# A change to a kernel

A Trainium2 kernel in raw Bass. Each change is traced through the code before it is run; then its result is given, and at the end why.

## The inputs

From the reference program:

~~~python
kernel_name = 'mk_gnn_preln_d4_gnn_r16_d17c29'
~~~

The reference program's inputs, by name, type and shape:

~~~text
x: float32 [6250, 256]
src: int32 [106250]
dst: int32 [106250]
edge_type_8: int32 [106250]
L0_gnn_Wq: float32 [256, 256]
L0_gnn_bq: float32 [256]
L0_gnn_Wk: float32 [256, 256]
L0_gnn_bk: float32 [256]
L0_gnn_Wv: float32 [256, 256]
L0_gnn_bv: float32 [256]
L1_gnn_W_in: float32 [256, 256]
L1_gnn_b_in: float32 [256]
L1_gnn_W_out: float32 [256, 256]
L1_gnn_b_out: float32 [256]
L1_gnn_W_ih: float32 [768, 512]
L1_gnn_b_ih: float32 [768]
L1_gnn_W_hh: float32 [768, 256]
L1_gnn_b_hh: float32 [768]
L2_gnn_weight: float32 [8, 256, 256]
L2_gnn_sl_w: float32 [256, 256]
L2_gnn_sl_b: float32 [256]
L3_gnn_W: float32 [256, 256]
L3_gnn_att_src: float32 [8, 32]
L3_gnn_att_dst: float32 [8, 32]
L3_gnn_bias: float32 [256]
L3_gnn_gamma: float32 [256]
L3_gnn_beta: float32 [256]
~~~

## The kernel

This version passes the check below. Parts that the changes do not touch are left out, as marked.

~~~python
from contextlib import ExitStack
import numpy as np
import concourse.bass as bass
from concourse import mybir
F32, I32, U8, BF16 = mybir.dt.float32, mybir.dt.int32, mybir.dt.uint8, mybir.dt.bfloat16
ALU, ACT, AX = mybir.AluOpType, mybir.ActivationFunctionType, mybir.AxisListType
DVE = mybir.EngineType.DVE
PE = mybir.EngineType.PE
P = 128
N, D, HEADS, DH, RELS, EDGES = 6250, 256, 8, 32, 8, 106250
TILES = 50
NP = TILES * P
# ... lines 13 to 18 left out
ACCW = D + HEADS
KHW = D + 1
SUMW = ACCW + HEADS
# ... lines 22 to 28 left out
class Chain:
    def __init__(self, sem):
        self.sem, self.base, self.n = sem, 0, 0
# ... lines 32 to 41 left out
    def step(self, ins):
        ins.then_inc(self.sem, 1)
        self.n += 1
        return self.n
    def wait(self, n=None):
        self.eng.wait_ge(self.sem, self.base + (self.n if n is None else n))
    def then(self, ins):
        self.step(ins)
        self.wait()
# ... lines 51 to 53 left out
def build(nc, ctx, a, out):
    def sb(name, shape, dt=F32):
        return ctx.enter_context(nc.sbuf_tensor(name, shape, dt))
    def sem(name):
        return ctx.enter_context(nc.semaphore(name))
# ... lines 59 to 79 left out
    kh3 = kh[:, :].rearrange("p (t f) -> p t f", f=KHW)
# ... lines 81 to 106 left out
    small = sb("small", [P, 64])
# ... lines 108 to 112 left out
    def now(i, p, n=2):
        return n * i + p + n + 1
# ... lines 115 to 120 left out
    weights_sem = sem("weights")
# ... lines 122 to 150 left out
            self.local_i, self.tile1_s = of_i[:, 8 * KEYS:8 * KEYS + SLOTS], of_i[:, 9 * KEYS:9 * KEYS + SLOTS]
            self.back16, self.on16 = (self.keys[1 - SORTED][0:GROUPS, k * KEYS // 2:(k + 1) * KEYS // 2].bitcast(BF16)
                                      .rearrange("p (s e) -> p s e", e=P) for k in range(2))
            self.local_rows_i = of_i[0:GROUPS, 4 * KEYS:5 * KEYS].rearrange("p (s e) -> p s e", e=P)
            self.ends_i = of_i[:, 10 * KEYS:10 * KEYS + SLOTS]
            self.ends_f = of[:, 11 * KEYS:11 * KEYS + SLOTS]
        def upper(self, half, d):
            at = 9 * KEYS + half * KEYS // 2
            return self.of[:, at:at + KEYS // 2].rearrange("p (n d) -> p n d", d=d)
    local_rows = acc[0:GROUPS, 12 * KEYS:12 * KEYS + KEYS // 2].bitcast(BF16).rearrange("p (s e) -> p s e", e=P)
    first, second = SortRoom(acc[:, 0:12 * KEYS]), SortRoom(kh[:, 0:12 * KEYS])
    tcount = wts[:, 0:PROWS * PBLK]
    tile1_pad = wts[0:PROWS, 256:256 + PBLK]
    tile1_pad_i = small[0:PROWS, 16:16 + PBLK].bitcast(I32)
    n_i, rest_i, pad_i = (wts[0:PROWS, 288 + 16 * k:288 + 16 * k + PBLK].bitcast(I32) for k in range(3))
    pad_f = wts[0:PROWS, 336:336 + PBLK]
    part_f = wts[:, 352:353]
    part_i = wts[:, 353:354].bitcast(I32)
    PHASES = LAST_K - FIRST_K
    bit_i = wts[:, 360:360 + PHASES + 1].bitcast(I32)
# ... lines 171 to 177 stand in the diff
    consts = sem("consts")
    v_own = Chain(sem("v_own"))
    mask_ready, mask_used = sem("mask_ready"), sem("mask_used")
    cnt_ready, pads_ps, pads_ready, pads_in = sem("cnt_ready"), sem("pads_ps"), sem("pads_ready"), sem("pads_in")
    cols_ready, cols_turned, upper_kept = sem("cols_ready"), sem("cols_turned"), sem("upper_kept")
    W0 = 3 * D
    place0 = rows[0:3, :, :].rearrange("p r w -> p (r w)")
    bias_rest, bias_cut = place0[:, 0:W0], place0[:, W0:W0 + W0 // 2].bitcast(BF16)
    brow = oht[0:3, :, :, :].rearrange("p h g e -> p (h g e)")[:, 0:W0 // 2].bitcast(BF16)
    ones16 = oht[0:3, :, :, :].rearrange("p h g e -> p (h g e)")[:, W0 // 2:W0 // 2 + P // 2].bitcast(BF16)
    below = small[0:3, 42:44]
    bias_split = sem("bias_split")
    def give(eng, n, *sems):
        for s in sems:
            eng.sem_inc(s, n)
    def kmajor(w, k):
        return w.rearrange("(k p) n -> p k n", p=P)
    scale_q = 1.0 / float(np.sqrt(DH))
    BATCH, XBATCHES = 5, 4
    AHEAD = 14
    IN_MASKS, IN_MERGES = (24, 28, 32, 36, 40, 44), 26
    flat = rows[:, :, :].rearrange("p r w -> p (r w)")
    oh_flat = oh[:, :, :, :].rearrange("p h g e -> p (h g e)")
    w0_rows = wts[:, 512:512 + 2 * W0]
    d_at = [W0 + W0 // 2]
    def dense_place(size, count):
        at = d_at[0]
        d_at[0] += count * size
        assert d_at[0] <= RING * ROW
        return [flat[:, at + k * size:at + (k + 1) * size] for k in range(count)]
    x_batch = dense_place(BATCH * D, XBATCHES - 1) + [oh_flat[:, 0:BATCH * D]]
# ... lines 209 to 215 stand in the diff
    a_ready, b_ready = sem("a_ready"), sem("b_ready")
    qv_ps, key_sb, inverse_made = sem("qv_ps"), sem("key_sb"), sem("inverse_made")
    qv_stored = [*out_a, sem("out_a2")]
    def x_of(t):
        b = t // BATCH
        return x_batch[b % XBATCHES][:, (t % BATCH) * D:(t % BATCH + 1) * D]
    def dense_load(pool, b):
        if b >= XBATCHES:
            pool.wait_ge(norm_ready, BATCH * (b - XBATCHES + 1))
        pool.dma_start(x_batch[b % XBATCHES].rearrange("p (t d) -> p t d", d=D),
                     a["x"][b * BATCH * P:(b + 1) * BATCH * P, :].rearrange("(t p) d -> p t d", p=P)).then_inc(ring[b], 16)
    def dense_store(sp, t):
        sp.wait_ge(b_ready, t + 1)
        sp.dma_start(tile_rows(qv_tab, t), d_qv[t % 3]).then_inc(qv_stored[t % 3], 16)
    def dense_inverse(dve, c, b):
        at = slice(b * BATCH, (b + 1) * BATCH)
        dve.wait_ge(std_ready, b + 1)
        c.then(nc.vector.reciprocal(d_rsd[:, at], d_sd[:, at]))
        nc.vector.tensor_tensor(d_shift[:, at], d_mean[:, at], d_rsd[:, at], ALU.mult).then_inc(inverse_made, 1)
    def dense_scalar(act):
        s = nc.scalar
        def mean(t):
# ... lines 238 to 240 left out
            if t >= 2:
                act.wait_ge(a_ready, t - 1)
            s.activation(junk[t % 2], x_of(t), ACT.Identity, scale=-1.0 / D, accum_out=d_mean[:, t:t + 1]).then_inc(a_ready, 1)
        def variance(t):
            act.wait_ge(a_ready, t + 1)
            if t >= 2:
                act.wait_ge(var_ready, t - 1)
            s.activation(junk[2 + t % 2], x_of(t), ACT.Square, bias=d_mean[:, t:t + 1],
                         accum_out=d_var[:, t:t + 1]).then_inc(var_ready, 1)
            if t % BATCH == BATCH - 1:
                at = slice(t + 1 - BATCH, t + 1)
                act.wait_ge(var_ready, t + 1)
                s.activation(d_sd[:, at], d_var[:, at], ACT.Sqrt, bias=eps, scale=1.0 / D).then_inc(std_ready, 1)
        def normal(t):
            if t % BATCH == 0:
                act.wait_ge(inverse_made, t // BATCH + 1)
            if t >= 3:
                act.wait_ge(turn_ps, t - 2)
            s.activation(d_nb[t % 3], x_of(t), ACT.Identity, bias=d_shift[:, t:t + 1],
                         scale=d_rsd[:, t:t + 1]).then_inc(norm_ready, 1)
        def hidden(t):
# ... lines 262 to 264 left out
            s.activation(d_ht[t % 2], psum[:, 6, 0:D], ACT.Relu).then_inc(ht_ready, 1)
        def keep(t):
# ... lines 267 to 270 left out
            s.copy(heads_of(d_qv[t % 3][:, D:]), by_head(psum[:, 4 + t % 2, D:2 * D])).then_inc(b_ready, 1)
            act.wait_ge(proj_ps, t + 1)
            s.copy(kh3[:, t:t + 1, 0:D].rearrange("p a f -> p (a f)"), psum[:, 7, 0:D]).then_inc(key_sb, 1)
# ... lines 274 to 277 left out
        for t in range(AHEAD - 1):
            variance(t)
        normal(0)
        normal(1)
        hidden(0)
        for t in range(TILES):
            if t + AHEAD < TILES:
                mean(t + AHEAD)
            if t + AHEAD - 1 < TILES:
                variance(t + AHEAD - 1)
            if t + 2 < TILES:
                normal(t + 2)
# ... lines 290 to 293 left out
    def dense_tensor(pe):
        def turn_normal(t):
            pe.wait_ge(norm_ready, t + 1)
# ... lines 297 to 301 left out
        def product(to, t, at, size):
            for k in range(2):
                nc.tensor.matmul(to, d_ht[t % 2][:, k * P:(k + 1) * P], w0_rows[:, k * W0 + at:k * W0 + at + size],
                                 start=k == 0, stop=False)
            return nc.tensor.matmul(to, ones16, brow[:, at:at + size], start=False, stop=True)
        pe.wait_ge(weights_sem, 16)
# ... lines 308 to 310 left out
        for t in range(TILES):
            pe.wait_ge(ht_ready, t + 1)
            if t >= 2:
                pe.wait_ge(b_ready, t - 1)
# ... lines 315 to 324 left out
    def const_sync(sp):
        for to, name in ((first.u_dst, "dst"), (first.u_src, "src"), (first.u_typ, "typ")):
            sp.dma_start(to, a[name].rearrange("p c -> (p c)").rearrange("(r k) -> r k", k=KEYS)).then_inc(loaded, 16)
        sp.dma_start(bias_rest, a["b0"].to_broadcast([3, W0])).then_inc(loaded, 16)
        sp.dma_start(w0_rows.rearrange("p (k n) -> p k n", k=2), kmajor(a["w0"], 2)).then_inc(weights_sem, 16)
        for t in range(TILES):
            dense_store(sp, t)
            if t == 4:
                sp.wait_ge(pads_ready, 1)
                sp.dma_start(first.keys_i[0][EROWS:P, :], first.pads.rearrange("r b j -> r (b j)")).then_inc(pads_in, 16)
        sp.wait_ge(pads_in, 16)
        for b in range(3):
            sp.wait_ge(qv_stored[b], 16 * ((TILES - 1 - b) // 3 + 1))
    def const_gpsimd(pool):
        g = nc.gpsimd
        for b in range(TILES // BATCH, RING):
            pool.dma_start(wts[:, 5400 + 8 * b:5408 + 8 * b], a["x"][0:P, 0:8]).then_inc(ring[b], 16)
        for b in range(2):
            dense_load(pool, b)
        imprecise = dict(allow_small_or_imprecise_dtypes=True)
        g.iota(iota_row[:, :], [[1, P]], base=0, channel_multiplier=0, **imprecise).then_inc(consts, 1)
        g.iota(part_f, [[1, 1]], base=0, channel_multiplier=1, **imprecise).then_inc(consts, 1)
        g.iota(tile1_pad, [[1, PBLK]], base=1, channel_multiplier=PBLK, **imprecise).then_inc(consts, 1)
# ... lines 348 to 353 stand in the diff
        pool.wait_ge(consts, CONSTS - 1)
        g.affine_select(out=ident[:, :], in_=ident[:, :], compare_op=ALU.not_equal, fill=1.0,
                        base=0, pattern=[[-1, P]], channel_multiplier=1).then_inc(consts, 1)
        for b in range(2, XBATCHES):
            dense_load(pool, b)
        split_bias(pool)
        for b in range(XBATCHES, TILES // BATCH):
            dense_load(pool, b)
        for b in range(TILES // BATCH, RING):
            pool.wait_ge(ring[b], landed(-1))
    def split_bias(pool):
        g = nc.gpsimd
        pool.wait_ge(loaded, 64)
        g.memset(ones16, 1.0).then_inc(bias_split, 1)
        g.tensor_scalar(below[:, 0:1], part_f[0:3], 1.0, None, ALU.min).then_inc(bias_split, 1)
        g.tensor_scalar(below[:, 1:2], part_f[0:3], -1.0, 0.0, ALU.add, ALU.max).then_inc(bias_split, 1)
        for k in range(2):
            g.tensor_copy(bias_cut, bias_rest).then_inc(bias_split, 1)
            pool.wait_ge(bias_split, 3 * k + 4)
            g.tensor_scalar(bias_cut, bias_cut, below[:, k:k + 1], None, ALU.mult).then_inc(bias_split, 1)
            pool.wait_ge(bias_split, 3 * k + 5)
            g.tensor_tensor(bias_rest, bias_rest, bias_cut, ALU.subtract).then_inc(bias_split, 1)
# ... lines 376 to 380 left out
    def merge(c, to, of, d, flip=False, hi=None):
        v = nc.vector
        lo, hi = blocks(of, d)[:, :, 0], blocks(of, d)[:, :, 1] if hi is None else hi
        to_lo, to_hi = blocks(to, d)[:, :, 0], blocks(to, d)[:, :, 1]
# ... lines 385 to 389 left out
    def const_vector(dve):
# ... lines 391 to 406 left out
        dve.wait_ge(consts, CONSTS)
# ... lines 408 to 465 left out
    def const_scalar(act):
        act.wait_ge(consts, CONSTS)
# ... lines 468 to 482 left out
    def const_tensor(pe):
        t = nc.tensor
        pe.wait_ge(consts, CONSTS)
# ... lines 486 to 502 left out
        for m in range(PHASES):
            for half, stages in enumerate((1, m + 1)):
                at = (at + stages) % 2
# ... lines 506 to 523 left out
    def reload_sync(sp):
        sp.wait_ge(flags_set, 1)
        for to, of in ((breaks_on, first.on16), (breaks_back, first.back16), (node_rows, local_rows)):
            sp.dma_start(to.rearrange("(g s) e -> g s e", s=GROUP), of).then_inc(flags_out, 16)
# ... lines 528 to 589 left out
            half = slice(b * SLOTS // 2, (b + 1) * SLOTS // 2)
            mm = nc.tensor.matmul(psum[:, 2 + b, 0:SLOTS // 2], last_node, last_slot[:, half], start=True, stop=True)
        mm.then_inc(marks_turned, 1)
    def reload_scalar(act):
        give(act, 2, var_ready, norm_ready, a_ready, b_ready, ht_ready, turn_ps, proj_ps)
        give(act, 2 + TILES - TILES // BATCH, std_ready)
        for p in range(2):
            give(act, 16 * (TILES // 2 + 1), x_in[p])
            give(act, 16 * (TILES // 2 + 1 - ((TILES - 1 - p) // 3 + 1)), out_a[p])
    stage_of(sync=reload_sync, vector=reload_vector, tensor=reload_tensor, scalar=reload_scalar)
    TI = TILES // 2
    place = [0]
    def carve(*shape, part=P, of=flat):
        size = int(np.prod(shape))
        at = place[0]
        place[0] += 2 * size
        assert place[0] <= of.shape[1]
        return [of[0:part, at + p * size:at + (p + 1) * size] for p in range(2)]
    xb, nb, ht = carve(D), carve(D), carve(D)
    stats, mv = carve(6), carve(2)
# ... lines 610 to 615 stand in the diff
        nc.vector.tensor_scalar_add(ve[p], mv[p][:, 1:2], 1e-5).then_inc(var_ready, 1)
    def root(act, i, p):
        act.wait_ge(var_ready, now(i, p))
        nc.scalar.activation(sd[p], ve[p], ACT.Sqrt).then_inc(std_ready, 1)
    def normalise(dve, c, i, p, x):
        dve.wait_ge(std_ready, now(i, p))
        c.then(nc.vector.reciprocal(rsd[p], sd[p]))
        nc.vector.tensor_scalar(nb[p], x[p], mv[p][:, 0:1], rsd[p], ALU.subtract,
                                ALU.mult).then_inc(norm_ready, 1)
    def turn(pe, i, p):
        pe.wait_ge(norm_ready, now(i, p))
        for k in range(2):
            mm = nc.tensor.transpose(psum[:, p, k * P:(k + 1) * P], nb[p][:, k * P:(k + 1) * P], ident[:, :])
        mm.then_inc(turn_ps, 1)
    def turned_relu(act, ip, p):
        act.wait_ge(turn_ps, now(ip, p))
        nc.scalar.activation(ht[p], psum[:, p, 0:D], ACT.Relu).then_inc(ht_ready, 1)
    def project(to, p, w, width, at, size):
        for k in range(2):
            mm = nc.tensor.matmul(to, ht[p][:, k * P:(k + 1) * P], w[:, k * width + at:k * width + at + size],
                                  start=k == 0, stop=k == 1)
        return mm
    def load_weights(sp, *pairs):
        for to, of in pairs:
            sp.dma_start(to, of).then_inc(weights_sem, 16)
# ... lines 641 to 651 left out
    def gather_ahead(pool, m, to, table, index):
        if m >= HELD and m % AT_ONCE == 0:
            pool.wait_ge(agg_done, RING + SLOTS + m - HELD + AT_ONCE)
        nc.gpsimd.indirect_dma_start(to, None, table,
# ... lines 656 to 672 left out
    def one_hots(act, g, s0, local):
        of = oh[:, g % 2]
        act.wait_ge(agg_done, RING + SLOTS + GROUP * (g - 1))
        for s in range(GROUP):
            sq = nc.scalar.activation(of[:, s], iota_row[:, :], ACT.Square, scale=-1.0, bias=local[:, s0 + s:s0 + s + 1])
        sq.then_inc(squares_ready, 1)
        act.wait_ge(squares_ready, g + 1)
        nc.scalar.activation(of, of, ACT.Relu, scale=-1.0, bias=1.0).then_inc(oh_ready, 1)
    def aggregate(pe, j, b, row, banks=(6, 7)):
        pe.wait_ge(acc_done, now(j, b - len(banks), RING))
        nc.tensor.matmul(psum[:, banks[b % len(banks)], 0:row.shape[1]], oh[:, b // GROUP, b % GROUP], row,
                         start=True, stop=True).then_inc(agg_done, 1)
    def accumulate(dve, j, b, place, width, banks=(6, 7), sums=acc):
        dve.wait_ge(agg_done, now(j, b, RING))
        dve.wait_ge(acc_done, now(j, b - 1, RING))
        to = at_place(sums, place, width)
        nc.vector.tensor_tensor(to, to, psum[:, banks[b % len(banks)], 0:width], ALU.add).then_inc(acc_done, 1)
# ... lines 690 to 702 left out
    def accumulate_run(dve, n, base, place, plan, sums=acc):
# ... lines 704 to 706 left out
        to = at_place(sums, place, width)
        nc.vector.tensor_tensor(to, to, slot_bank(n, plan), ALU.add).then_inc(acc_done, 1)
# ... lines 709 to 720 left out
    def dot_attention():
# ... lines 722 to 796 left out
        def on_sync(sp):
            for to, of in ((dl_tab, dl), (last_tab, last)):
                sp.dma_start(to, of).then_inc(flags_out, 16)
            for g in groups:
# ... lines 801 to 806 left out
                if h == 0:
                    if t >= 2:
                        sp.wait_ge(across_ready, nth(t - 2))
                    for to, of in ((on16, breaks_on), (back16, breaks_back)):
                        sp.dma_start(to[t % 2][:, 0:P], of[t * SPAN:(t + 1) * SPAN, :].unsqueeze(0)
# ... lines 812 to 923 left out
        def far_of(act, g):
            act.wait_ge(group_in[g % 2], 16 * (g // 2 + 1))
            nc.scalar.activation(far16[g % 2], far16[g % 2], ACT.Square, bias=minus_part).then_inc(far_ready, 1)
        def near(act, g):
# ... lines 928 to 930 left out
            nc.scalar.activation(oht[:, g % 2], far16[g % 2], ACT.Relu, scale=-1.0, bias=1.0).then_inc(oht_sb, 1)
        def keep_turned(act, g):
# ... lines 933 to 935 left out
            nc.scalar.activation(hot[g % len(hot)].rearrange("p g e -> p (g e)"), ps_turn, ACT.Relu, scale=-1.0,
                                 bias=1.0).then_inc(wide_ready, 1)
# ... lines 938 to 945 left out
        def inherit(act, t):
            act.wait_ge(mark_ready, done(t))
            act.wait_ge(bound_ready, t)
            nc.scalar.activation(inherited[t % 2], by_link(bound[1 - t % 2])[:, :, LINK - 1], ACT.Identity,
                                 bias=first_link[t % 2], scale=-1.0).then_inc(inherit_ready, 1)
        def lower_factor(act, t):
            act.wait_ge(fall_ps, nth(t))
            nc.scalar.activation(alpha[t % 2], ps_fall, ACT.Exp, scale=-1.0).then_inc(alpha_ready, 1)
# ... lines 954 to 1036 left out
        def add(dve, t, s, places):
# ... lines 1038 to 1040 left out
            to = at_place(acc, places[s % GROUP], ACCW)
            nc.vector.tensor_tensor(to, to, psum[:, banks[n % len(banks)], 0:ACCW], ALU.add).then_inc(acc_done, 1)
# ... lines 1043 to 1057 left out
        def on_vector(dve):
# ... lines 1059 to 1070 left out
            c.wait()
            places = places_at(0, 0)
            for t in spans:
# ... lines 1074 to 1079 left out
                c.wait()
# ... lines 1081 to 1134 left out
    def edge_attention():
# ... lines 1136 to 1210 left out
        def on_sync(sp):
            for g in groups:
# ... lines 1213 to 1218 left out
                if h == 0:
                    if t >= 2:
                        sp.wait_ge(across_ready, nth(t - 2))
                    for to, of in ((on16, breaks_on), (back16, breaks_back)):
                        sp.dma_start(to[t % 2][:, 0:P], of[t * SPAN:(t + 1) * SPAN, :].unsqueeze(0)
# ... lines 1224 to 1324 left out
        def far_of(act, g):
            act.wait_ge(node_in[g % 2], IN_DOT + 16 * (g // 2 + 1))
            nc.scalar.activation(far16[g % 2], far16[g % 2], ACT.Square, bias=minus_part).then_inc(far_ready, 1)
        def near(act, g):
# ... lines 1329 to 1331 left out
            nc.scalar.activation(oht16[g % 2], far16[g % 2], ACT.Relu, scale=-1.0, bias=1.0).then_inc(oht_sb, 1)
        def keep_turned(act, g):
# ... lines 1334 to 1336 left out
            nc.scalar.activation(hot[g % len(hot)].rearrange("p g e -> p (g e)"), ps_turn, ACT.Relu, scale=-1.0,
                                 bias=1.0).then_inc(wide_ready, 1)
# ... lines 1339 to 1346 left out
        def inherit(act, t):
            act.wait_ge(mark_ready, done(t))
            act.wait_ge(bound_ready, nth(t - 1))
            nc.scalar.activation(inherited[t % 2], by_link(bound[1 - t % 2])[:, :, LINK - 1], ACT.Identity,
                                 bias=first_link[t % 2], scale=-1.0).then_inc(inherit_ready, 1)
        def lower_factor(act, t):
            act.wait_ge(fall_ps, nth(t))
            nc.scalar.activation(alpha[t % 2], ps_fall, ACT.Exp, scale=-1.0).then_inc(alpha_ready, 1)
# ... lines 1355 to 1428 left out
        def add(dve, t, s, places):
# ... lines 1430 to 1432 left out
            to = at_place(acc, places[s], SUMW)
            nc.vector.tensor_tensor(to, to, psum[:, banks[n % len(banks)], 0:SUMW], ALU.add).then_inc(acc_done, 1)
# ... lines 1435 to 1447 left out
        def on_vector(dve):
# ... lines 1449 to 1458 left out
            for t in spans:
# ... lines 1460 to 1462 left out
                c.wait()
# ... lines 1464 to 1495 left out
                    weigh_values(dve, t + 1, 1)
                for s in range(14, SPAN):
                    add(dve, t, s, places)
                if more:
                    places = acc_places((t + 1) * SPAN, SPAN)
            dve.wait_ge(acc_done, summed(SLOTS - 1))
        stage_of(sync=on_sync, gpsimd=on_gpsimd, tensor=on_tensor, scalar=on_scalar, vector=on_vector)
    dot_attention()
    place[0] = common_end
    x1b = [row for _ in range(2) for row in carve(D)]
    x1_out = rows_out[0:4]
    def uses_of(k, before, buffers=4):
        return (before - 1 - k) // buffers + 1
    def x1_stored(t):
        return 16 * (t // 4 + 1)
    zinv_all = flat[:, 3200:3200 + TILES * HEADS].rearrange("p (t h) -> p t h", h=HEADS)
    def at_tile(t, stages=2):
        return stages * TI + t // 2, t % 2
    def norm_steps(dve, c, x, stages):
# ... lines 1515 to 1534 stand in the diff
            if t >= 2:
                sp.wait_ge(a_ready, prev(i, p))
            sp.dma_start(xb[p], tile_rows(a["x"], t)).then_inc(x_in[p], 16)
        def store_hidden(t):
            i, p = at_tile(t, 1)
            sp.wait_ge(b_ready, now(i, p))
            sp.dma_start(tile_rows(h1_tab, t), kh3[:, t:t + 1, 0:D].rearrange("p a f -> p (a f)")).then_inc(out_b[p], 16)
        load(0)
        load(1)
        for to, of in ((dl, dl_tab), (last, last_tab)):
            sp.dma_start(to, of).then_inc(flags_out, 16)
        for t in range(TILES):
            sp.wait_ge(a_ready, now(*at_tile(t, 1)))
            sp.dma_start(tile_rows(x1_tab, t), x1b[t % 4]).then_inc(x1_out[t % 4], 16)
            if t + 2 < TILES:
                load(t + 2)
            if t >= 1:
                store_hidden(t - 1)
        store_hidden(TILES - 1)
        for p in range(2):
            sp.wait_ge(out_b[p], 16 * (TI + 1))
        for t in range(TILES - 4, TILES):
            sp.wait_ge(x1_out[t % 4], x1_stored(t))
        sp.wait_ge(flags_out, KEPT + 32)
# ... lines 1559 to 1568 stand in the diff
                ALU.mult))
        def added(t, n):
            i, p = at_tile(t, 1)
            c.wait(n)
            dve.wait_ge(x_in[p], 16 * (i + 2))
            v.tensor_tensor(x1b[t % 4], x1b[t % 4], xb[p], ALU.add).then_inc(a_ready, 1)
        c.then(v.tensor_scalar_max(zinv_all, z, 1e-16))
# ... lines 1576 to 1582 stand in the diff
                after_n = scaled(t + 1)
# ... lines 1584 to 1595 stand in the diff
    raw_w = [flat[:, 4224 + 4 * W3D + 2 * D * w:4224 + 4 * W3D + 2 * D * (w + 1)] for w in range(2)]
    folded = wts[:, 2560:2560 + 4 * W3D].rearrange("p (k n) -> p k n", k=4)
    w_hh = oht_flat[:, 0:2 * W3D].rearrange("p (k n) -> p k n", k=2)
    gb_in = oht_flat[0:6, 2 * W3D:2 * W3D + 2 * D].bitcast(BF16)
    assert W3D == 3 * D
    bias_col = small[:, 24:28]
    bias_row, bias_add = wts[0:1, 0:10 * D], flat[0:1, 2624:2624 + 2 * D]
    bias_part = [flat[0:1, 4224 + k * 5 * D:4224 + (k + 1) * 5 * D].bitcast(BF16) for k in range(3)]
    fold_in, fold_turned, fold_kept = sem("fold_in"), sem("fold_turned"), sem("fold_kept")
    rows_ps, rows_kept, fold_ps, fold_sb = sem("rows_ps"), sem("rows_kept"), sem("fold_ps"), sem("fold_sb")
    part_made, parts_placed = sem("part_made"), sem("parts_placed")
    def l0e_gpsimd(pool):
        g = nc.gpsimd
        b1 = a["b1"]
        pool.dma_start(raw_ih, kmajor(a["w_ih"], 4)).then_inc(fold_in, 16)
        for w, name in enumerate(("w_in", "w_out")):
            pool.dma_start(raw_w[w].rearrange("p (k n) -> p k n", k=2), kmajor(a[name], 2)).then_inc(fold_in, 16)
        for k in range(4):
            pool.dma_start(bias_col[:, k:k + 1], b1[:, k * P:(k + 1) * P].rearrange("a p -> p a")).then_inc(fold_in, 16)
        pool.dma_start(w_hh, kmajor(a["w_hh"], 2)).then_inc(fold_in, 16)
# ... lines 1616 to 1623 left out
        for k in range(3):
            pool.wait_ge(part_made, 2 + 2 * k)
            g.tensor_copy(bias_part[k], bias_row).then_inc(part_made, 1)
            if k < 2:
                pool.wait_ge(part_made, 3 + 2 * k)
                g.tensor_tensor(bias_row, bias_row, bias_part[k], ALU.subtract).then_inc(part_made, 1)
# ... lines 1630 to 1658 left out
                    for o in range(2):
                        mm = t.matmul(psum[:, 6 + n, 0:size], raw_w[w][:, o * D + k * P:o * D + (k + 1) * P],
                                      raw_ih[:, 2 * w + o, at:at + size], start=o == 0, stop=o == 1)
                    mm.then_inc(fold_ps, 1)
    def l0e_scalar(act):
        def fold():
            for w in range(2):
                act.wait_ge(fold_turned, w + 1)
                nc.scalar.copy(raw_w[w], psum[:, w, :]).then_inc(fold_kept, 1)
                yield
            for w in range(2):
                for n, (at, size) in enumerate(((0, 2 * D), (2 * D, D))):
                    act.wait_ge(rows_ps, 2 * w + n + 1)
                    nc.scalar.copy(bias_row[:, 4 * D + w * W3D + at:4 * D + w * W3D + at + size],
                                   psum[0:1, 2 + 2 * w + n, 0:size]).then_inc(rows_kept, 1)
                    yield
            for w in range(2):
                for k in range(2):
                    for n, (at, size) in enumerate(((0, 2 * D), (2 * D, D))):
                        act.wait_ge(fold_ps, 4 * w + 2 * k + n + 1)
# ... lines 1679 to 1691 stand in the diff
    stage_of(gpsimd=l0e_gpsimd, sync=l0e_sync, vector=l0e_vector, scalar=l0e_scalar, tensor=l0e_tensor)
    K1 = ITERS
    out_src_i = wts[:, 512:512 + SLOTS].bitcast(I32)
    out_dl = wts[:, 512 + SLOTS:512 + 2 * SLOTS]
    ends_in, ones_set, by_source = sem("ends_in"), sem("ones_set"), sem("by_source")
    due = {}
    def sort_by_source(dve, c):
        v = nc.vector
        c.step(v.memset(tcount, 0.0))
        dve.wait_ge(ends_in, 32)
        c.then(v.tensor_scalar(second.tile1_i, second.u_src, float(P), None, ALU.add))
        yield None
        c.then(v.tensor_scalar(second.tile1_i, second.tile1_i, 7, None, ALU.logical_shift_right))
        yield None
        c.then(v.tensor_scalar(second.tile1_b, second.tile1_i, 1.0, None, ALU.mult))
        yield None
        for t in range(TILES - 1):
            if t >= MASKS:
                dve.wait_ge(mask_used, TILES - 1 + t - MASKS + 1)
            v.tensor_scalar(second.mask[t % MASKS], second.tile1_b, float(t + 1), None, ALU.is_equal).then_inc(mask_ready, 1)
            yield "count", t
        c.step(v.tensor_scalar(second.tile1_i, second.tile1_i, TILE_BIT, None, ALU.logical_shift_left))
        c.then(v.tensor_scalar(second.low_i, second.u_src, P - 1, None, ALU.bitwise_and))
# ... lines 1715 to 1748 left out
        for m in range(PHASES):
# ... lines 1750 to 1752 left out
            yield "turn", (2 * m, at)
# ... lines 1754 to 1763 left out
            yield "turn", (2 * m + 1, at)
# ... lines 1765 to 1789 left out
        for k in range(5):
            c.step(v.memset(kh3[:, 10 * k:10 * (k + 1), :], 0.0))
            yield None
        c.wait()
# ... lines 1794 to 1800 left out
    marks6 = small[:, 28:40].rearrange("p (q c) -> p q c", q=2)
    g_max = small[:, 40:42]
# ... lines 1803 to 1811 left out
    def l1_sync(sp):
        for to, name in ((second.u_src, "src"), (second.u_dst, "dst")):
            sp.dma_start(to, a[name].rearrange("p c -> (p c)").rearrange("(r k) -> r k", k=KEYS)).then_inc(ends_in, 16)
# ... lines 1815 to 1831 left out
        for p in range(2):
            sp.wait_ge(part_out[p], 16 * TI)
# ... lines 1834 to 1842 left out
    def l1_vector(dve):
        v, c = nc.vector, v_own.bind(dve)
        def halve(t, phase):
# ... lines 1846 to 1853 left out
            if phase == 1:
                c.wait()
                c.step(v.reciprocal(rdeg[:, t:t + 1], g_max[:, p:p + 1]))
            if phase == 2:
                c.wait()
# ... lines 1859 to 1873 left out
        dve.wait_ge(acc_done, now(K1 + 2 * ITERS - 1, RING - 1, RING))
    def l1_scalar(act):
# ... lines 1876 to 1899 left out
        for n in range(2 * SLOTS):
# ... lines 1901 to 1903 left out
            if what == "turn":
# ... lines 1905 to 1911 left out
    def l1_tensor(pe):
# ... lines 1913 to 1969 left out
        for n in range(2 * SLOTS):
# ... lines 1971 to 1982 left out
            if what == "turn":
# ... lines 1984 to 1996 left out
        sem(n) for n in ("pre_ready", "base_ready", "gt_ps", "gt_sb", "gate_ps"))
    gate_sum, new_sum, gate_sb, new_ready, cand_ready, step_ready = (
        sem(n) for n in ("gate_sum", "new_sum", "gate_sb", "new_ready", "cand_ready", "step_ready"))
# ... lines 2000 to 2002 left out
    def mix_sync(sp):
        def load(t):
            i, p = at_tile(t)
# ... lines 2006 to 2010 left out
            if t >= 2:
                sp.wait_ge(xs_ready, t - 1)
                sp.wait_ge(norm_ready, prev(i, p))
# ... lines 2014 to 2016 left out
        for t in range(TILES):
            i, p = at_tile(t)
# ... lines 2019 to 2021 left out
            sp.wait_ge(a_ready, now(i, p))
            sp.dma_start(hw_tab[t * P * RELS:(t + 1) * P * RELS, :].rearrange("(n r) f -> n (r f)", r=RELS),
                         hwb[p]).then_inc(out_a[p], 16)
            sp.wait_ge(b_ready, now(i, p))
            sp.dma_start(tile_rows(xs_tab, t), xsb[p]).then_inc(out_b[p], 16)
        for p in range(2):
            sp.wait_ge(out_a[p], 16 * (2 * TI + 1))
            sp.wait_ge(out_b[p], 16 * (2 * TI + 1))
    def mix_gpsimd(pool):
        g = nc.gpsimd
        def base(t):
            i, p = at_tile(t)
# ... lines 2034 to 2036 left out
        pool.wait_ge(weights_sem, 16 + 32)
        base(0)
        for t in range(TILES):
            i, p = at_tile(t)
# ... lines 2041 to 2046 left out
            pool.wait_ge(out_b[p], 16 * (i - TI + 1))
            g.tensor_tensor(xsb[p], gx[p], b2_rows, ALU.add).then_inc(xs_ready, 1)
    def mix_vector(dve):
        v, c = nc.vector, v_own.bind(dve)
        def prepare(t):
            p, other = t % 2, kh3[:, t:t + 1, :].rearrange("p a f -> p (a f)")
# ... lines 2053 to 2058 left out
        def unit(t):
            i, p = at_tile(t)
# ... lines 2061 to 2073 left out
            c.then(v.tensor_tensor(gcand[p], gcand[p], gh[p], ALU.subtract))
# ... lines 2075 to 2081 left out
        for t in range(TILES):
            i, p = at_tile(t)
# ... lines 2084 to 2086 left out
            dve.wait_ge(out_a[p], 16 * (i - TI + 1))
            v.tensor_copy(hwb[p][:, 1536:2048], psum[:, 6, :]).then_inc(a_ready, 1)
            dve.wait_ge(chunk_ps, 5 * t + 5)
            dve.wait_ge(xs_ready, t + 1)
            v.tensor_tensor(xsb[p], psum[:, 7, 0:D], xsb[p], ALU.add).then_inc(b_ready, 1)
    def mix_scalar(act):
# ... lines 2093 to 2110 left out
        root(act, *at_tile(0))
        for t in range(TILES):
            i, p = at_tile(t)
            act.wait_ge(turn_ps, now(i - TI, p))
            s.activation(ht[p], ps_norm, ACT.Relu).then_inc(ht_ready, 1)
            if t + 1 < TILES:
                gate(t + 1)
            act.wait_ge(out_a[p], 16 * (i - TI + 1))
            for k, (at, size) in enumerate(CHUNKS[:ON_ACT]):
                if k == 2 and t + 1 < TILES:
                    root(act, *at_tile(t + 1))
                act.wait_ge(chunk_ps, 5 * t + k + 1)
                s.copy(hwb[p][:, at:at + size], psum[:, 3 + k, :]).then_inc(chunk_act, 1)
    def mix_tensor(pe):
        t_ = nc.tensor
        def turn_out(t):
# ... lines 2127 to 2130 left out
            if t >= 2:
                i, q = at_tile(t - 2)
                pe.wait_ge(ht_ready, now(i - TI, q))
# ... lines 2134 to 2136 left out
        def gates(t, to, at, size, freed):
# ... lines 2138 to 2141 left out
            for k in range(2):
                t_.matmul(to, gturned[p][:, k * P:(k + 1) * P], folded[:, 2 + k, at:at + size],
                          start=k == 0, stop=False)
            t_.matmul(to, marks3_row[p], gb_out[:, at:at + size], start=False, stop=True).then_inc(gate_ps, 1)
        def turn_norm(t):
            i, p = at_tile(t)
            pe.wait_ge(norm_ready, now(i, p))
            pe.wait_ge(gt_sb, min(t + 2, TILES))
            for k in range(2):
                mm = t_.transpose(ps_norm[:, k * P:(k + 1) * P], nb[p][:, k * P:(k + 1) * P], ident[:, :])
# ... lines 2152 to 2156 left out
        pe.wait_ge(weights_sem, 16 + 32)
        for t in range(TILES):
            i, p = at_tile(t)
# ... lines 2160 to 2166 left out
            pe.wait_ge(ht_ready, now(i - TI, p))
            for k, (at, size) in enumerate(CHUNKS):
                if t >= 1:
                    if k < ON_ACT:
                        pe.wait_ge(chunk_act, ON_ACT * (t - 1) + k + 1)
                    elif k == ON_ACT:
                        pe.wait_ge(a_ready, now(*at_tile(t - 1)))
                    else:
                        pe.wait_ge(b_ready, now(*at_tile(t - 1)))
# ... lines 2176 to 2191 left out
    def l2_vector(dve):
# ... lines 2193 to 2199 left out
        for n in range(SLOTS):
# ... lines 2201 to 2204 left out
            if n == 2 * RING + 4:
                dve.wait_ge(att_in, 32 * ((ITERS + 1) // 2) + 16)
                dve.wait_ge(weights_sem, 16 + 32 + 16)
# ... lines 2208 to 2210 left out
        dve.wait_ge(acc_done, now(K2 + ITERS - 1, RING - 1, RING))
# ... lines 2212 to 2223 left out
    xs4, x3b, xr = ([row for _ in range(2) for row in carve(n)] for n in (D, D, ACCW))
    xs_in, x3_out, xh_out = (*x_in, *h_in), (*out_b, *part_out), (*out_a, *rows_out[4:6])
    x_used = sem("x_used")
    def xs_landed(t):
        return 16 * ((3 * TI + 1 if t % 4 < 2 else TI) + t // 4 + 1)
    def x3_stored(t):
        return 16 * ((2 * TI + 1 if t % 4 < 2 else TI) + t // 4 + 1)
    def xh_stored(t):
        return 16 * ((2 * TI + 1 if t % 4 < 2 else 0) + t // 4 + 1)
    pairs = kh[:, 3072:3072 + TILES * 2 * HEADS].rearrange("p (t a h) -> p t a h", a=2, h=HEADS)
    def l3_sync(sp):
# ... lines 2235 to 2238 left out
        def store_rows(t):
            sp.wait_ge(act_evac, now(t // 2, t % 2))
            sp.dma_start(tile_rows(xh_tab, t), xr[t % 4]).then_inc(xh_out[t % 4], 16)
        for t in range(3):
            load(t)
        for t in range(TILES):
            if t + 3 < TILES:
                load(t + 3)
            sp.wait_ge(a_ready, now(*at_tile(t, 3)))
            sp.dma_start(tile_rows(x3_tab, t), x3b[t % 4]).then_inc(x3_out[t % 4], 16)
            if t >= 1:
                store_rows(t - 1)
        store_rows(TILES - 1)
        for t in range(TILES - 4, TILES):
            sp.wait_ge(x3_out[t % 4], x3_stored(t))
            sp.wait_ge(xh_out[t % 4], xh_stored(t))
    def l3_vector(dve):
        v, c = nc.vector, v_own.bind(dve)
        def sums(t):
            dve.wait_ge(xs_in[t % 4], xs_landed(t))
            if t >= 4:
# ... lines 2260 to 2273 stand in the diff
                sums(t + 1)
            n = inverse(t)
# ... lines 2276 to 2286 stand in the diff
        c.then(v.tensor_tensor(own3, pairs[:, :, 0], pairs[:, :, 1], ALU.add))
        c.step(v.scalar_tensor_tensor(own, own, 0.2, own, ALU.mult, ALU.max))
        for k in range(2):
            c.then(v.tensor_tensor(adst_parts[:, :, k + 1], adst_parts[:, :, k], adst_cut[:, :, k], ALU.subtract))
    def l3_scalar(act):
        def evacuate(t):
            i, p = at_tile(t, 3)
            act.wait_ge(proj_ps, now(i - 2 * TI, p))
            if t >= 4:
                act.wait_ge(xh_out[t % 4], xh_stored(t - 4))
            nc.scalar.copy(heads_of(xr[t % 4]), by_head(psum[:, 2 + p, 0:D]))
# ... lines 2298 to 2319 stand in the diff
    stage_of(sync=l3_sync, vector=l3_vector, scalar=l3_scalar, tensor=l3_tensor)
    edge_attention()
    bias_b, gamma_b, beta_b = bcast[:, 2 * D:3 * D], bcast[:, 3 * D:4 * D], bcast[:, 4 * D:5 * D]
    FULL, REST = N // P, N % P
    NT, FXH, FX, SQ = FULL + 1, 4, 4, 4
    fxh = [flat[:, k * ACCW:(k + 1) * ACCW] for k in range(FXH)]
    fx = [flat[:, 1280 + k * D:1280 + (k + 1) * D] for k in range(FX)]
    sq = [flat[:, 3072 + k * D:3072 + (k + 1) * D] for k in range(SQ)]
    first_b = flat[:, 4352:4352 + D]
    by_edges, by_own, top_f = (kh[:, 8192 + k * TILES * HEADS:8192 + (k + 1) * TILES * HEADS] for k in range(3))
    def t8(ap):
        return ap.rearrange("p (t h) -> p t h", h=HEADS)
    def count_of(t):
        return P if t < FULL else REST
    def total_of(t):
        return heads_of(acc3[0:count_of(t), t:t + 1, 0:ACCW].rearrange("p a f -> p (a f)"))
    def own_row(t):
        return heads_of(fxh[t % FXH][0:count_of(t)])
    def of_tile(factor, t):
# ... lines 2339 to 2344 left out
        sem(n) for n in ("row_ready", "sq_used", "mean_ps", "sq_ready", "var_ps", "var_sb", "gain_ready"))
# ... lines 2346 to 2348 left out
    def own_landed(t):
        return 16 * (TI + t // FXH + 1)
# ... lines 2351 to 2353 left out
    def final_vector(dve):
# ... lines 2355 to 2359 left out
        c.step(v.tensor_tensor(by_edges, by_edges, top_f, ALU.subtract))
        c.then(v.tensor_tensor(by_own, own, top_f, ALU.subtract))
# ... lines 2362 to 2372 left out
        def add_own(t, n):
            c.wait(n)
# ... lines 2375 to 2383 left out
        for t in range(1, LEAD):
            after_n = weigh(t + 1)
            add_own(t, n)
            n = after_n
        dve.wait_ge(first_ps, 1)
        c.then(v.scalar_tensor_tensor(shift_b, psum[:, 2, 0:D], -1.0 / P, bias_b, ALU.mult, ALU.add))
        for t in range(NT):
            u = t + LEAD
            if u + 1 < NT:
                after_n = weigh(u + 1)
            shift(t)
            if u < NT:
                add_own(u, n)
                n = after_n
# ... lines 2398 to 2401 left out
        c.then(v.scalar_tensor_tensor(shift_b, psum[:, 1, 0:D], 1.0 / N, shift_b, ALU.mult, ALU.subtract))
# ... lines 2403 to 2407 left out
        c.then(v.tensor_tensor(lift_b, beta_b, mean_b, ALU.subtract))
        def scale(t):
# ... lines 2410 to 2413 left out
        n = scale(0)
        for t in range(NT):
            if t + 1 < NT:
                after_n = scale(t + 1)
            c.wait(n)
            n = after_n
# ... lines 2420 to 2434 left out
    def final_scalar(act):
# ... lines 2436 to 2444 left out
        nc.scalar.activation(gain_b, shift_b, ACT.Sqrt).then_inc(gain_ready, 1)
# ... lines 2446 to 2475 left out
    def start_vector(dve):
        give(dve, 2, score_ready)
        give(dve, 8, pair_used, msg_ready)
        give(dve, RING, acc_done)
    def start_scalar(act):
        give(act, 2, act_evac, mark_ready, alpha_ready, weight_ready)
        give(act, 2, oht_sb)
    def start_tensor(pe):
        give(pe, 2, score_ps)
        give(pe, 2, oht_ps)
        give(pe, 8, key_ps)
        give(pe, RING, agg_done)
# ... lines 2488 to 2543 left out
~~~

## The check

Each version is built for the chip and then run in the instruction-level simulator with its race detector on. The run must end, and the outputs must be finite and agree with the reference within bounds. A version can fail by a data race, a semaphore race, a deadlock, NaN or inf, wrong values, a read of memory that it has not written, or a refusal by the build. The simulator fills memory that was never written with NaN and refuses most reads of bytes that still belong to an earlier tile. The race detector takes semaphore waits and drains, with what follows from them, as order. Queue order serves between TensorE's matmuls and transposes, except in the row-tile case below; on another engine it does not order a compute instruction's write after an earlier compute instruction's read, whatever the distance. It also counts as data races, when nothing orders them, two engines on one PSUM bank and 32-partition quadrant, reads included; two matmuls from different row tiles of one tiling mode into one bank and quadrant; and two Pool instructions in which different Q7 cores both read or both write the same 16 partitions, the cores being counted from each operand's start partition. A wait on an engine's compute instruction covers its earlier compute instructions. Most reads of SBUF or PSUM bytes last written under another tensor's name are refused, padding included.

## Change 1, to the kernel above

~~~diff
--- before.py
+++ after.py
@@ -171,7 +171,7 @@
     turn_i = wts[:, 376:376 + PHASES].bitcast(I32)
     turn_f = small[:, 0:PHASES]
     sign0 = small[:, 8:9]
-    CONSTS = 10
+    CONSTS = 11
     one_b = small[:, 10:11].bitcast(BF16)[:, 0:1]
     minus_part = small[:, 46:47]
     loaded = sem("loaded")
@@ -209,7 +209,7 @@
     d_nb, d_ht, d_qv = dense_place(D, 3), dense_place(D, 2), dense_place(ROW, 3)
     junk = [of.bitcast(BF16) for of in dense_place(D // 2, 3)] + [oh_flat[:, BATCH * D:BATCH * D + D // 2].bitcast(BF16)]
     d_mean, d_var, d_sd, d_rsd, d_shift = (oh_flat[:, BATCH * D + D + 64 * k:BATCH * D + D + 64 * k + TILES] for k in range(5))
-    eps = oh_flat[:, 2000:2001]
+    eps, eps_kept = oh_flat[:, 2000:2001], small[:, 48:49]
     x_in, out_a, out_b = ([sem(f"{n}{p}") for p in range(2)] for n in ("x_in", "out_a", "out_b"))
     var_ready, std_ready, norm_ready = sem("var_ready"), sem("std_ready"), sem("norm_ready")
     turn_ps, ht_ready, proj_ps = sem("turn_ps"), sem("ht_ready"), sem("proj_ps")
@@ -348,6 +348,7 @@
         g.memset(one_b, 1.0).then_inc(consts, 1)
         g.memset(tcount, 0.0).then_inc(consts, 1)
         g.memset(eps, 1e-5).then_inc(consts, 1)
+        g.memset(eps_kept, 1e-5).then_inc(consts, 1)
         g.iota(minus_part, [[1, 1]], base=0, channel_multiplier=-1, **imprecise).then_inc(consts, 1)
         g.memset(ones[:, :], 1.0).then_inc(consts, 1)
         g.memset(ident[:, :], 0.0).then_inc(consts, 1)
@@ -610,6 +611,7 @@
     ve, sd, rsd, zinv = carve(1), carve(1), carve(1), carve(HEADS)
     common_end = place[0]
     act_evac = sem("act_evac")
+    factor_ready = sem("factor_ready")
     def stats_of(dve, c, i, p, x):
         c.then(nc.vector.bn_stats(stats[p], x[p]))
         c.then(nc.vector.bn_aggr(mv[p], stats[p]))
@@ -1515,20 +1517,22 @@
         v = nc.vector
         def spread(t):
             return c.step(v.bn_stats(stats[t % 2], x[t % 4]))
-        def gather_stats(t, n):
-            c.wait(n)
-            return c.step(v.bn_aggr(mv[t % 2], stats[t % 2]))
         def variance(t, n):
             c.wait(n)
-            v.tensor_scalar_add(ve[t % 2], mv[t % 2][:, 1:2], 1e-5).then_inc(var_ready, 1)
+            v.bn_aggr(mv[t % 2], stats[t % 2]).then_inc(var_ready, 1)
         def inverse(t):
             dve.wait_ge(std_ready, now(*at_tile(t, stages)))
             return c.step(v.reciprocal(rsd[t % 2], sd[t % 2]))
-        def normal(t, n):
-            p = t % 2
+        def factors(t, n):
             c.wait(n)
-            v.tensor_scalar(nb[p], x[t % 4], mv[p][:, 0:1], rsd[p], ALU.subtract, ALU.mult).then_inc(norm_ready, 1)
-        return spread, gather_stats, variance, inverse, normal
+            v.tensor_scalar(ve[t % 2], mv[t % 2][:, 0:1], rsd[t % 2], -1.0, ALU.mult, ALU.mult).then_inc(factor_ready, 1)
+        return spread, variance, inverse, factors
+    def spread_root(act, t, stages):
+        act.wait_ge(var_ready, now(*at_tile(t, stages)))
+        nc.scalar.activation(sd[t % 2], mv[t % 2][:, 1:2], ACT.Sqrt, bias=eps_kept).then_inc(std_ready, 1)
+    def normal_relu(act, to, x, t, uses):
+        act.wait_ge(factor_ready, uses * TILES + t + 1)
+        return nc.scalar.activation(to, x[t % 4], ACT.Relu, bias=ve[t % 2], scale=rsd[t % 2])
     def l0e_sync(sp):
         def load(t):
             i, p = at_tile(t, 1)
@@ -1559,10 +1563,11 @@
     def l0e_vector(dve):
         v, c = nc.vector, v_own.bind(dve)
         z = acc3[:, :, 0:ACCW].rearrange("p t (h d) -> p t h d", d=HW)[:, :, :, DH]
-        spread, gather_stats, variance, inverse, normal = norm_steps(dve, c, x1b, 1)
+        spread, variance, inverse, factors = norm_steps(dve, c, x1b, 1)
         def scaled(t):
             if t >= 4:
                 dve.wait_ge(x1_out[t % 4], x1_stored(t - 4))
+                dve.wait_ge(b_ready, now(*at_tile(t - 4, 1)))
             return c.step(v.tensor_tensor(
                 by_head(x1b[t % 4]), heads_of(acc3[:, t:t + 1, 0:ACCW].rearrange("p a f -> p (a f)")),
                 zinv_all[:, t:t + 1, :].rearrange("p a h -> p (a h)").unsqueeze(2).to_broadcast([P, HEADS, DH]),
@@ -1576,7 +1581,7 @@
         c.then(v.reciprocal(zinv_all, zinv_all))
         added(0, scaled(0))
         dve.wait_ge(a_ready, now(*at_tile(0, 1)))
-        variance(0, gather_stats(0, spread(0)))
+        variance(0, spread(0))
         for t in range(TILES):
             more = t + 1 < TILES
             if more:
@@ -1584,12 +1589,10 @@
             n = inverse(t)
             if more:
                 added(t + 1, after_n)
-            normal(t, n)
+            factors(t, n)
             if more:
                 dve.wait_ge(a_ready, now(*at_tile(t + 1, 1)))
-                after_n = spread(t + 1)
-                after_n = gather_stats(t + 1, after_n)
-                variance(t + 1, after_n)
+                variance(t + 1, spread(t + 1))
     W3D = 3 * D
     assert place[0] <= 2624
     raw_ih = flat[:, 4224:4224 + 4 * W3D].rearrange("p (k n) -> p k n", k=4)
@@ -1679,13 +1682,11 @@
                         nc.scalar.copy(folded[:, 2 * w + k, at:at + size], psum[:, 6 + n, 0:size]).then_inc(fold_sb, 1)
                         yield
         folding = fold()
-        root(act, *at_tile(0, 1))
+        spread_root(act, 0, 1)
         for t in range(TILES):
-            i, p = at_tile(t, 1)
+            normal_relu(act, kh3[:, t:t + 1, 0:D].rearrange("p a f -> p (a f)"), x1b, t, 0).then_inc(b_ready, 1)
             if t + 1 < TILES:
-                root(act, *at_tile(t + 1, 1))
-            act.wait_ge(norm_ready, now(i, p))
-            nc.scalar.activation(kh3[:, t:t + 1, 0:D].rearrange("p a f -> p (a f)"), nb[p], ACT.Relu).then_inc(b_ready, 1)
+                spread_root(act, t + 1, 1)
             if t >= 20:
                 next(folding, None)
         assert next(folding, "end") == "end"
@@ -2260,14 +2261,13 @@
                 dve.wait_ge(x3_out[t % 4], x3_stored(t - 4))
             v.scalar_tensor_tensor(x3b[t % 4], acc3[:, t:t + 1, 0:D].rearrange("p a f -> p (a f)"), rdeg[:, t:t + 1],
                                    xs4[t % 4], ALU.mult, ALU.add).then_inc(x_used, 1)
-        spread, gather_stats, variance, inverse, normal = norm_steps(dve, c, x3b, 3)
+        spread, variance, inverse, factors = norm_steps(dve, c, x3b, 3)
         def residual(t):
-            i, p = at_tile(t, 3)
-            dve.wait_ge(norm_ready, now(i, p))
-            v.scalar_tensor_tensor(x3b[t % 4], nb[p], 0.0, x3b[t % 4], ALU.max, ALU.add).then_inc(a_ready, 1)
+            dve.wait_ge(norm_ready, now(*at_tile(t, 2)))
+            v.tensor_tensor(x3b[t % 4], nb[t % 2], x3b[t % 4], ALU.add).then_inc(a_ready, 1)
         sums(0)
         dve.wait_ge(x_used, 1)
-        variance(0, gather_stats(0, spread(0)))
+        variance(0, spread(0))
         for t in range(TILES):
             more = t + 1 < TILES
             if more:
@@ -2276,11 +2276,12 @@
             if more:
                 dve.wait_ge(x_used, t + 2)
                 after_n = spread(t + 1)
-            normal(t, n)
+            factors(t, n)
             if more:
-                after_n = gather_stats(t + 1, after_n)
                 variance(t + 1, after_n)
-            residual(t)
+            if t >= 1:
+                residual(t - 1)
+        residual(TILES - 1)
         dve.wait_ge(act_evac, now(*at_tile(TILES - 1, 0)))
         c.step(v.tensor_scalar(adst_at_i, tile_i, 4.0 * ADSTW, float(ADST_AT), ALU.mult, ALU.add))
         c.step(v.tensor_copy(adst_parts[:, :, 0], pairs[:, :, 1]))
@@ -2298,22 +2299,25 @@
             nc.scalar.copy(ends_of(xr[t % 4]), psum[:, 2 + p, D:D + HEADS])
             nc.scalar.copy(pairs[:, t], psum[:, 2 + p, D:D + 2 * HEADS].rearrange(
                 "p (a h) -> p a h", h=HEADS)).then_inc(act_evac, 1)
-        root(act, *at_tile(0, 3))
+        spread_root(act, 0, 3)
+        for t in range(TILES + 2):
+            if t < TILES:
+                if t >= 2:
+                    act.wait_ge(a_ready, now(*at_tile(t - 2, 3)))
+                normal_relu(act, nb[t % 2], x3b, t, 1).then_inc(norm_ready, 1)
+            if t + 1 < TILES:
+                spread_root(act, t + 1, 3)
+            if 1 <= t <= TILES:
+                turned_relu(act, *at_tile(t - 1))
+            if t >= 2:
+                evacuate(t - 2)
+    def l3_tensor(pe):
+        pe.wait_ge(weights_sem, 16 + 32 + 16)
+        turn(pe, *at_tile(0))
         for t in range(TILES):
             i, p = at_tile(t, 3)
             if t + 1 < TILES:
-                root(act, *at_tile(t + 1, 3))
-            turned_relu(act, i - TI, p)
-            if t >= 1:
-                evacuate(t - 1)
-        evacuate(TILES - 1)
-    def l3_tensor(pe):
-        pe.wait_ge(weights_sem, 16 + 32 + 16)
-        turn(pe, *at_tile(0, 3))
-        for t in range(TILES):
-            i, p = at_tile(t, 3)
-            if t + 1 < TILES:
-                turn(pe, *at_tile(t + 1, 3))
+                turn(pe, *at_tile(t + 1))
             pe.wait_ge(ht_ready, now(i - TI, p))
             pe.wait_ge(act_evac, prev(t // 2, p))
             project(psum[:, 2 + p, 0:W3], p, w3_rows, W3, 0, W3).then_inc(proj_ps, 1)
~~~

### Trace

1. The diff, hunk by hunk.
- `CONSTS` goes from 10 to 11.
- `eps_kept = small[:, 48:49]` is new.
- Pool gains `g.memset(eps_kept, 1e-5)` with an increment of `consts`.
- The semaphore `factor_ready` is new.
- `norm_steps`: `bn_aggr` now raises `var_ready`, the add of 1e-5 is gone, and `factors` writes `ve = -mean * rsd` and raises `factor_ready`. The old `normal`, which raised `norm_ready`, is removed. `spread_root` and `normal_relu` run on ScalarE.
- `l0e_vector`: `scaled` gains a `b_ready` wait, and `factors` replaces `normal`.
- `l0e_scalar`: `normal_relu` writes `kh3` directly from `x1b` and raises `b_ready`. The wait on `norm_ready` is gone.
- `l3_vector`: `residual` waits at stage 2 of `norm_ready` and runs one tile late.
- `l3_scalar`: `normal_relu` writes `nb` and raises `norm_ready`; `turned_relu` and `evacuate` are delayed.
- `l3_tensor`: `turn` uses `at_tile(t)`, stage 2.

2. Does the constants count still balance? Before `pool.wait_ge(consts, CONSTS - 1)` the increments are three iotas, `one_b`, `tcount`, `eps`, `eps_kept`, `minus_part`, `ones` and `ident`: 10 = 11 - 1. The `affine_select` makes 11, which the engines wait for. In `small`, the printed users are 0:PHASES, 8, 10, 16 onward for PBLK, 24:28, 28:40, 40:42, 42:44 and 46. Column 48 meets none of them; other users in left-out lines cannot be judged.

3. Are the new operands legal? `factors` is `tensor_scalar` with a [P,1] pointer and the immediate -1.0. The activation takes pointer bias and scale in SBUF, computing Relu(rsd*x - mean*rsd). The value equals the old normalise followed by relu. Sqrt(var + 1e-5) with `eps_kept` as bias equals the old root. The arithmetic is sound.

4. l0e counts. `now(*at_tile(t, 1))` is 2*(25 + t//2) + t%2 + 3 = 53 + t. `std_ready` holds 10 from the dense stage plus 2 + 40 given, so 52, and `spread_root(0)` makes 53. `inverse(0)` waits for 53. `factor_ready` starts at 0; `normal_relu(act, ..., t, 0)` waits for t + 1, and `factors(t)` supplies it. First trip: `variance(0)`, root 0, `inverse(0)`, `factors(0)`, relu 0, root 1. On ScalarE root t+1 comes after relu t, which needs only `factors(t)`; on VectorE `inverse(t+1)` comes after that. No cycle. The last trip, t = 49, has no root 50 and no `variance(50)`.

5. l0e buffer reuse. Could `inverse(t)` overwrite `rsd[t % 2]` while relu t-2 reads it? It waits for root t, issued on ScalarE after relu t-1, and a wait on a compute instruction covers its engine's earlier compute instructions. The same wait protects `ve`. Could `bn_aggr(t+1)` overwrite `mv` under root t-1? VectorE has already waited for root t in `inverse(t)`. Could root t+1 overwrite `sd` under `reciprocal(t-1)`? Relu t has waited for `factor_ready` t+1, later on VectorE. `x1b[t % 4]` is rewritten at t >= 4 only after `dve.wait_ge(b_ready, now(*at_tile(t - 4, 1)))`, the new line, closing the new ScalarE read. For tile 4 that is 53, raised by relu 0, long before. l0e completes.

6. Which increments went with the removed block? Old `normal` raised `norm_ready` 50 times in l0e and 50 times in l3. The running total in the old code: dense `normal` 50, `give(act, 2, ... norm_ready ...)` 2, making 52; l0e to 102; mix to 152; l3 from 153. This agrees with the old waits: l0e `now(i, p)` from 53, mix from 103, l3 `now(i, p)` at stage 3 from 153. Since the old version passes, mix contributes 50.

7. New totals: 52 after reload, still 52 after l0e, 102 after mix, then l3 from 103. The new l3 waits use that: `dve.wait_ge(norm_ready, now(*at_tile(t, 2)))` is 103 + t, and `turn(pe, *at_tile(t))` waits 103 + t. So l3 was renumbered by one stage. Was mix? The diff has no hunk in mix.

8. Mix waits. In `mix_tensor`, `turn_norm(t)` has `i, p = at_tile(t)` and `pe.wait_ge(norm_ready, now(i, p))`. For t = 0, i = 50 and p = 0, so the threshold is 103. The first mix normalisation takes the count from 52 to 53. Even all 50 mix normalisations would give 102. For t = 24 the threshold is 127, for t = 49 it is 152.

9. Can something else supply the missing 50? The only other source is `normal_relu(...).then_inc(norm_ready, 1)` in `l3_scalar`. ScalarE reaches it after finishing `mix_scalar`, which for its first tile does `act.wait_ge(turn_ps, now(i - TI, p))`, i = 50, so 53. `turn_ps` holds 50 + 2 = 52 and needs the mix turn of tile 0, which is the transpose in `turn_norm(0)` behind the wait for 103. TensorE waits for `norm_ready`, ScalarE waits for `turn_ps`, and the l3 increments lie behind ScalarE. That is a closed cycle. The SP load at t = 2 also has `sp.wait_ge(norm_ready, prev(i, p))`, and if `prev` is the threshold one pair earlier, it asks for 103 as well. The body of `prev` is left out, but the TensorE cycle does not need it.

10. Could a left-out line, such as an extra give, fill the gap? It would have to be in unchanged code, and the old ladder 53, 103, 153 leaves no room for 50 spare increments: with them, the old waits would be met before their data was ready.

11. Remaining place, l3. ScalarE: relu 0, root 1; then relu 1, root 2, `turned_relu` 0; at t = 2 it waits for `a_ready` of tile 0, raised by `residual(0)` on VectorE trip t = 1 after `factors(1)` and `variance(2)`. No cycle. `nb[t % 2]` reuse under TensorE is covered by the earlier `turned_relu(t - 2)` wait on `turn_ps`. `factor_ready` waits from 51 match 50 already raised. No fault here, though it is never reached.

12. Weighing. The l0e stage should run clean, and its new accesses are ordered. The first fault met is in mix: TensorE waits for `norm_ready` 103 when at most 102 can be reached and the rest lie behind ScalarE's own wait. It is certain on every schedule, so the run is expected to hang.

Verdict before the run: it deadlocks (chance of passing: 3 in 100).

### Result

The version deadlocked.

~~~text
DeadlockException: Deadlock detected!
simulate(): machine quiescent with 15 timeline(s) still parked — deadlock:
  Core 0: PE waits for ACT, ACT waits for PE.
  Core 0: PE is stuck at I-77945 (EventSemaphore, just before kernel.py:2152): norm_ready (Sem139) is 53 and must be >= 103. ACT I-60218 (Activation, kernel.py:1535) would add 1, but comes 1634 instructions after I-58066, where
~~~

## Trying a fix

Steps 6 to 9 found this: 50 `norm_ready` increments left l0e, yet mix kept its thresholds. Tile 0 needs 103 and the message shows 53, which is 52 plus one mix increment; ACT kernel.py:1535 is the `normal_relu` of l3. The text is cut after "where". The ladder needs its 50 back.

~~~diff
--- before.py
+++ after.py
@@ -593,5 +593,6 @@
         mm.then_inc(marks_turned, 1)
     def reload_scalar(act):
-        give(act, 2, var_ready, norm_ready, a_ready, b_ready, ht_ready, turn_ps, proj_ps)
+        give(act, 2, var_ready, a_ready, b_ready, ht_ready, turn_ps, proj_ps)
+        give(act, 2 + TILES, norm_ready)
         give(act, 2 + TILES - TILES // BATCH, std_ready)
         for p in range(2):
@@ -2264,5 +2265,5 @@
         spread, variance, inverse, factors = norm_steps(dve, c, x3b, 3)
         def residual(t):
-            dve.wait_ge(norm_ready, now(*at_tile(t, 2)))
+            dve.wait_ge(norm_ready, now(*at_tile(t, 3)))
             v.tensor_tensor(x3b[t % 4], nb[t % 2], x3b[t % 4], ALU.add).then_inc(a_ready, 1)
         sums(0)
@@ -2314,9 +2315,9 @@
     def l3_tensor(pe):
         pe.wait_ge(weights_sem, 16 + 32 + 16)
-        turn(pe, *at_tile(0))
+        turn(pe, *at_tile(0, 3))
         for t in range(TILES):
             i, p = at_tile(t, 3)
             if t + 1 < TILES:
-                turn(pe, *at_tile(t + 1))
+                turn(pe, *at_tile(t + 1, 3))
             pe.wait_ge(ht_ready, now(i - TI, p))
             pe.wait_ge(act_evac, prev(t // 2, p))
~~~

Reload now leaves `norm_ready` at 102, so mix fills 103 to 152 and l3 continues from 153, where both its waiters are moved. Mix waits in left-out lines keep their numbers too. The extra increments sit where the old two did, before VectorE's mix increments. The `turn_ps` numbers are unaffected. The risk is a fault in the l3 schedule, which has not yet run; its buffer reuses trace as ordered. Chance of passing: 86 in 100.

The patched version passed the check.

The pass confirms that 52 increments given in `reload_scalar`, with the three l3 call sites numbered at stage 3, let mix and l3 finish without a reported race or wrong value; the patched version was not run on a chip. The patch cures the fault and gives up neither an overlap nor a part of the change. That mix waits in left-out lines keep fitting numbers was a guess, which the pass supports.

## Why change 1 failed

The rule that decides the case is the code's own numbering: `now(*at_tile(t, stages))` gives 53 + t, 103 + t and 153 + t for stages 1, 2 and 3, so a stage's waits count every increment of the stages before it. Before the change, the old `normal` in l0e filled 53 to 102 and so protected the mix waits. The waits are ordinary semaphore waits in the program, so a chip would hang too; not run.

The trace in hindsight. The forecast before the run was right, and steps 6 to 9 decided it. Step 9 assumed the value of `prev` for the SP load but said that the cycle did not need it. Step 10 argued against a hidden give from the old thresholds, and the count in the message settles that doubt. The patched version keeps `eps_kept` and the order of the l3 loop and passes, which bears out step 11's schedule; its numbers for `norm_ready` there moved up by one stage. The pass also shows no clash on column 48 of `small`, which step 2 had left open.

To carry over. When a change removes a semaphore's increments from one stage of a kernel whose waits count cumulatively across stages, recompute the running total at each later stage, including stages that the diff does not touch.
